# A change to a kernel

A Trainium2 kernel in raw Bass. Each change is traced through the code before it is run; then its result is given, and at the end why.

## The inputs

From the reference program:

~~~python
kernel_name = 'mk_conv_preact_d4_conv_nchw64_r2_9d4c15'
~~~

The reference program's inputs, by name, type and shape:

~~~text
x: float32 [2, 32, 64, 64]
L0_conv_conv_w: float32 [32, 32, 3, 3]
L0_conv_off_w: float32 [18, 32, 3, 3]
L0_conv_off_b: float32 [18]
L0_conv_mask_w: float32 [9, 32, 3, 3]
L0_conv_mask_b: float32 [9]
L0_conv_gamma: float32 [32]
L0_conv_beta: float32 [32]
L1_conv_weight: float32 [32, 32, 1, 1]
L1_conv_alpha_x: float32 []
L1_conv_alpha_w: float32 []
L2_conv_offset_w: float32 [18, 32, 3, 3]
L2_conv_offset_b: float32 [18]
L2_conv_deform_w: float32 [32, 32, 3, 3]
L2_conv_deform_b: float32 [32]
L3_conv_w1: float32 [32, 32]
L3_conv_b1: float32 [32]
L3_conv_w2: float32 [32, 32]
L3_conv_b2: float32 [32]
L3_conv_w3: float32 [32, 32]
L3_conv_b3: float32 [32]
~~~

## The kernel

This version passes the check below. Parts that the changes do not touch are left out, as marked.

~~~python
import concourse.bass as bass
from concourse import mybir
from contextlib import ExitStack
F32 = mybir.dt.float32
BF16 = mybir.dt.bfloat16
I32 = mybir.dt.int32
U32 = mybir.dt.uint32
ALU = mybir.AluOpType
ACT = mybir.ActivationFunctionType
AXIS_X = mybir.AxisListType.X
B, C, H, W = 2, 32, 64, 64
N = H * W
TAPS = 9
P = 128
TILES = N // P
# ... lines 16 to 19 left out
BLK = 512
NBLK = N // BLK
# ... lines 22 to 36 left out
ROW_SETS = BAND_ROWS // 4
DENSE = 3
DENSE_TILES = 11
GATHERED = (TILES - DENSE_TILES, TILES)
FIRST_OF = (0, GATHERED[0])
STEPS = DENSE * TAPS
TILE_AT = {n: i for i, n in enumerate(n for n in range(1, STEPS - 1) if n not in (5, 7, 14, 21))}
PAIRS = TILES // 2
KEY_QUADS = TILES // 4
FIRST_MERGED = 4
MERGED = (PAIRS - FIRST_MERGED) // 2
# ... lines 48 to 53 stand in the diff
FILLS_BESIDE = [[0, 1, 2], [3, 4, 5], [6, 7, 8], [9, 10], [11, 12], [13, 14], [15], []]
SCORED_BESIDE = [0, 0, 0, 4, 8, 8, 12, 0]
FILLS = FIRST_FILLS + NBLK - 2
SCORES, SUMS, FREE, SAMPLES = 0, 4, 5, 7
TOTALS = SAMPLES
HATS = 5
def build(nc, x, off_w, off_b, conv_w, gamma, beta, l1_w, l1_ax, l1_aw, off2_w, off2_b, conv2_w, conv2_b,
          w123, b123, out):
    ctx = ExitStack()
    with ctx:
        def sb(name, shape, dt=F32):
# ... lines 65 to 77 left out
        at = 2 * TAPS * CHUNK
# ... lines 79 to 91 left out
        scratch = sb("scratch", [P, 4096])
        work = sb("probs_and_weighted", [P, 4 * BLK + CORNERS * TAPS * C])
        keys = [work[:, KEY_QUADS * P * b:KEY_QUADS * P * (b + 1)] for b in range(B)]
# ... lines 95 to 98 left out
        q_rep = (y_all[:, 0:N], arena[:, 0:N])
# ... lines 100 to 163 left out
        quad_sums = tile_data[:, N // 2:N // 2 + KEY_QUADS * BLK].rearrange("p (s n) -> p s n", s=KEY_QUADS)
# ... lines 165 to 182 left out
        q_now = flat_quads[:, values + 2 * 4 * BLK:values + 9 * BLK]
# ... lines 184 to 227 left out
        g3_ready = sem("g3_ready"); filled = sem("bank_filled"); high_taken = sem("high_taken"); fill_read = sem("fill_read")
        weights_spread = sem("weights_spread"); rest_cols = sem("rest_columns"); q_ready = sem("q_ready")
# ... lines 230 to 232 left out
        sums_copied = sem("sums_copied"); probs_paired = sem("probs_paired"); quads_summed = sem("quads_summed"); totals_made = sem("totals_made"); totals_copied = sem("totals_copied"); stacked = sem("stacked"); stacks_copied = sem("stacks_copied"); quotient_steps = sem("quotient_steps"); sum_steps = sem("sum_steps"); residuals = sem("residuals_added")
# ... lines 234 to 238 left out
        NM_STEPS, SUM_STEPS = 5, 6
        def lin(n, scale=1, off=0):
            var, step, start = n
            if isinstance(var, int):
                return (var * step + start) * scale + off
            return var * (step * scale) + (start * scale + off)
        def wait(eng, semaphore, value):
            if not isinstance(value, int) or value > 0:
                eng.wait_ge(semaphore, value)
        NORM_0, NORM_BN, NORM_1, NORM_2, NORM_3 = 0, 1, 2, 3, 4
        BOTH = slice(0, B * C)
        IMAGE = [slice(C * b, C * b + C) for b in range(B)]
        def pair_of(i):
            return (i, 1, 0)
        def slot_of(b, pair, u):
            var, step, start = pair
            at = 2 * start + FIRST_OF[b] + u
            if isinstance(var, int):
# ... lines 257 to 273 left out
        def fill_bank(b, n):
            if isinstance(n, tuple):
# ... lines 276 to 280 left out
        FILL_AT = [(NBLK - 2, d) for d in range(1, KEY_QUADS)] + [(NBLK - 1, d) for d in range(KEY_QUADS)]
# ... lines 282 to 287 left out
        def rows_at(value, size=1):
            return slice(value, value + size) if isinstance(value, int) else bass.ds(value, size)
# ... lines 290 to 295 left out
        def quad_write(op, q, d, b, on_scalar=False, y0=0, y1=H):
# ... lines 297 to 302 left out
            if on_scalar:
                return op(dst, src, ACT.Identity, scale=scale, bias=bias)
            return op(dst, src, scale, bias, ALU.mult, ALU.add)
        def taken(b, fills):
            var, stp, start = fills
            if not isinstance(var, int):
                return (var, stp, start - 6 * (b + 1))
            n = start - FILLS * b
            passed = 0 if n <= NBLK else 6
            return (0, 0, start - passed - 6 * b)
        def fill_ahead(b, j):
            var, stp, start = j
            return (var, stp, start + FIRST_FILLS + FILLS * b)
        def before(b, j):
            if b and isinstance(j[0], int) and j[2] == 0:
                return 0, (0, 0, NBLK - 1)
            return b, (j[0], j[1], j[2] - 1)
        def has_totals(b, j):
            return b == 1 and not (isinstance(j[0], int) and j[2] == 0)
# ... lines 322 to 328 stand in the diff
                for b in range(B):
                    here = slice(N // 2 * h, N // 2 * (h + 1))
                    sp.dma_start(x_of[b][:, here], x[b].rearrange("c h w -> c (h w)")[:, here]).then_inc(x_loaded[h], 16)
            sp.dma_start(off_b_row[:, 0, :], off_b).then_inc(bias_loaded, 16)
            sp.dma_start(off_b_row[:, 1, 0:2 * TAPS], off2_b).then_inc(bias_loaded, 16)
            sp.wait_ge(weights_cleared, DEFORMS)
            for d, w in enumerate((off_w, off2_w)):
                for s, (sy, sx, cover) in enumerate(SHIFTS):
                    for dy, dx in cover:
                        q = 2 * dy + dx
                        sp.dma_start(off_w_sb[d][C * q:C * q + C, s, 0:OFFS - TAPS * d],
# ... lines 340 to 357 left out
            for m in range(PAIRS):
# ... lines 359 to 366 left out
                for c0, c1, loaded in ((0, CHUNK, pos_loaded[m % 2]),) if m else ((0, P, first_pos_loaded), (P, CHUNK, pos_loaded[0])):
                    for b in range(B):
                        src = bass.AP(pos_dram[b][h].tensor, (C * g + 1) * BLK + at + c0, [[0, W], [2 * BLK, TAPS], [1, c1 - c0]])
# ... lines 370 to 387 left out
            for m in range(STEPS // 3):
# ... lines 389 to 395 left out
                for taps, loaded in (((0, 1), first_bands), ((1, 3), bands_loaded[0])) if m == 0 else (((0, 3), bands_loaded[m % 2]),):
                    row, held = C * (4 - DENSE + m // 3) + 6 * (m % 3) + 2 * taps[0], taps[1] - taps[0]
                    w = width(3 * m)
                    for k, dst, from_x in ((0, band_x, 1), (2, band_id, 0), (1, band_y, 0)):
                        src = bass.AP(band_dram[k].tensor, (row + from_x) * BLK + BLK - w, [[0, P], [2 * BLK, held], [1, w]])
# ... lines 401 to 406 left out
        def _(pool):
# ... lines 408 to 470 left out
            def gather(table, out, rows, done):
                for k in range(TAPS):
                    pool.indirect_dma_start(
                        out=out[:, k * CORNERS * C:(k + 1) * CORNERS * C], out_offset=None, in_=table,
                        in_offset=bass.IndirectOffsetOnAxis(ap=index_u[:, rows, k:k + 1], axis=0),
                    ).then_inc(done, 16)
            def far_table():
# ... lines 478 to 488 left out
                for b in range(B):
                    for q in range(CORNERS):
                        dy, dx = q // 2, q % 2
                        for y in range(0, H, 8):
                            at = ((y + 1 - dy) * PITCH + 1 - dx) * CORNERS * C + C * q
                            dst = bass.AP(quad_table[0][b].tensor, at,
# ... lines 495 to 499 left out
            for d in range(DEFORMS):
                if d == 0:
                    pool.wait_ge(reach_known, 1)
                    near = pool.value_load(in_reach[0:1, 0:1], min_val=0, max_val=1)
                    with pool.If(near == 0):
# ... lines 505 to 508 left out
                        with pool.Fori(1, TILES) as i:
# ... lines 510 to 518 left out
                for b in range(B):
# ... lines 520 to 524 left out
                    with pool.Fori(1 if b == 0 else 0, GATHERED[b] // SLOTS) as i:
# ... lines 526 to 532 left out
            def sum_probs(j):
                var, stp, start = j
                for s in range(KEY_QUADS):
                    p = (var, KEY_QUADS * stp, KEY_QUADS * start + s)
                    pool.wait_ge(probs_ready, lin(p, 2, 2 * KEY_QUADS * NBLK + 2))
                    wait(pool, quads_summed, lin(p))
                    pool.tensor_tensor(pair_sums, probs[:, s % 2, 0:2 * BLK], probs[:, s % 2, 2 * BLK:4 * BLK], ALU.add)\
                        .then_inc(probs_paired, 1)
                    pool.wait_ge(probs_paired, lin(p, 1, 1))
                    wait(pool, totals_made, lin(j, 2, 0 if s >= 4 else -1))
                    pool.tensor_tensor(quad_sums[:, s, :], pair_sums[:, 0:BLK], pair_sums[:, BLK:2 * BLK], ALU.add)\
# ... lines 544 to 550 stand in the diff
            count, block_count = [0], [0]
            def step(ins):
                count[0] += 1
                ins.then_inc(dve, 1)
                v.wait_ge(dve, count[0])
            def normalise(n, rows, known, gammas=None):
                v.bn_aggr(mv[rows, n, 0:2], known).then_inc(var_ready, 1)
                v.wait_ge(dev_ready, n + 1)
                if gammas is None:
                    step(v.reciprocal(norm[rows, n, 0:1], mv[rows, n, 2:3]))
                    v.scalar_tensor_tensor(norm[rows, n, 1:2], mv[rows, n, 0:1], -1.0, norm[rows, n, 0:1],
# ... lines 562 to 596 left out
            def indices(b):
# ... lines 598 to 601 left out
                mine = slice(FIRST_OF[b], FIRST_OF[b] + GATHERED[b])
# ... lines 603 to 654 left out
            def weigh_rows(n, b, ky):
                v.wait_ge(rows_mixed, lin(n, 3, ky + 1))
                if ky == 0:
                    wait(v, halved[b] if b else l0_samples[b], lin(n))
# ... lines 659 to 665 left out
            def halve_rows(n, b):
                v.wait_ge(weighed[b], lin(n, 3, 3))
                out2 = MIXED[b][:, 0:HALF]
                if b:
                    wait(v, l0_sample_turned[b], lin(n, 1, -1))
                    out2 = halves_1[:, n[2] % 2, :, :].rearrange("p h n -> p (h n)")
                v.tensor_tensor(out2, MIXED[b][:, 0:HALF], MIXED[b][:, HALF:2 * HALF], ALU.add).then_inc(halved[b], 1)
            def sample_rows(n, b):
                v.wait_ge(halved[b], lin(n, 1, 1))
                wait(v, l0_sample_turned[b], lin(n))
# ... lines 676 to 684 left out
            def far_setup():
# ... lines 686 to 694 left out
                for b in range(B):
                    mine = slice(TILES * b, TILES * b + TILES)
# ... lines 697 to 720 left out
            def far_pair(n):
# ... lines 722 to 727 left out
                for b in range(B):
                    v.wait_ge(rows_mixed, lin(n, 3, 3))
                    wait(v, halved[b] if b else l0_samples[b], lin(n))
# ... lines 731 to 744 left out
            def sample_l0():
                near = v.value_load(in_reach[0:1, 0:1], min_val=0, max_val=1)
                with v.If(near == 1):
                    for t in range(4):
                        near_pair((0, 0, t))
                    with v.Fori(1, GROUPS) as g:
# ... lines 751 to 753 left out
                with v.If(near == 0):
# ... lines 755 to 757 left out
                    with v.Fori(1, GROUPS) as g:
# ... lines 759 to 762 left out
            def corner_products(n, weights, corners_of):
                wait(v, samples, lin(n))
# ... lines 765 to 769 left out
            def corner_sums(n, u):
                v.wait_ge(tile_steps, lin(n, 2, 1))
                half = 2 * TAPS * C
                v.tensor_tensor(weighted[:, 0:half], weighted[:, 0:half], weighted[:, half:2 * half], ALU.add)\
                    .then_inc(tile_steps, 1)
                v.wait_ge(tile_steps, lin(n, 2, 2))
                wait(v, turned, lin(n, 1, -1))
                v.tensor_tensor(sampled[:, u, :], weighted[:, 0:half // 2], weighted[:, half // 2:half], ALU.add)\
                    .then_inc(samples, 1)
            def weight_corners(b, pair, u, copied=True):
                var, stp, start = pair
                slot, turn = slot_of(b, pair, u)
                v.wait_ge(gathers[slot], lin(turn, 16 * TAPS, 16 * TAPS))
                own = lin((var, 2 * stp, 2 * start + FIRST_OF[b] + u))
                v.tensor_copy(index_u[:, slot, :], index_f[:, rows_at(own + SLOTS), :].rearrange("p a k -> p (a k)"))
                if copied:
                    wait(v, vals_and_weights, lin(tile_no(b, pair, u)))
# ... lines 787 to 790 left out
            def finish(b, pair, u):
# ... lines 792 to 794 left out
                here = slice(at, at + P) if isinstance(at, int) else bass.ds(at, P)
                v.scalar_tensor_tensor(x_of[b][:, here], psum[IMAGE[b], SAMPLES, 0:P], col[IMAGE[b], 2:3], x_of[b][:, here],
# ... lines 797 to 803 left out
            def place_bands():
# ... lines 805 to 823 left out
                for q in range(4):
                    mine = slice(C * q, C * q + C)
# ... lines 826 to 845 left out
            def finish_dense(i):
# ... lines 847 to 849 left out
                here = slice(BLK * j + BLK - w, BLK * j + BLK)
                v.scalar_tensor_tensor(x_of[0][:, here], psum[0:C, ADDED_BANK, 0:w], col[0:C, 2:3], x_of[0][:, here],
# ... lines 852 to 856 left out
                v.bn_stats(kept[:, 6 * j:6 * j + 6], x_of[0][:, here]).then_inc(finished_stat, 1)
            def dense_and_tiles():
                v.wait_ge(first_weights, 1)
                select_bands(0)
                before = None
                for n in range(STEPS):
                    tile = TILE_AT.get(n)
# ... lines 864 to 877 left out
                    if before is not None:
                        finish(0, pair_of(before // 2), before % 2)
                        if before % 4 == 3:
                            finished_block_stats(0, (0, 0, before // 4))
                        if before == GATHERED[0] - 1:
                            v.wait_ge(outs_read, GATHERED[0])
                            v.wait_ge(dense_read, 1)
                            j, kept = before // 4, stats[IMAGE[0], :, :].rearrange("p j k -> p (j k)")
# ... lines 886 to 891 left out
                    before = tile
                finish_dense(DENSE - 1)
            def add_relu():
                for q in range(4):
                    here = slice(N // 4 * q, N // 4 * (q + 1))
                    v.wait_ge(bn_out, q + 1)
                    v.tensor_tensor(xs[:, here], xs[:, here], ys[:, here], ALU.add).then_inc(relu_added, 1)
# ... lines 899 to 937 left out
            def read_fill(b, n, block=None):
# ... lines 939 to 942 left out
                here = slice(lo, lo + BLK) if isinstance(lo, int) else bass.ds(lo, BLK)
                fills = n if isinstance(n, tuple) else (0, 0, n + FILLS * b)
                bank = psum[:, fill_bank(b, n), :]
                if kind in "qk":
                    v.wait_ge(high_taken, lin(taken(b, fills), 1, 1))
                    if n == 0 and b == 0:
                        v.wait_ge(rest_cols, 1)
                    dst = (qa if kind == "q" else ka)[b][:, here]
# ... lines 951 to 962 left out
            def prepare_image_1(j, s):
# ... lines 964 to 977 left out
                if (j, s) == (NBLK - 1, 0):
                    read_fill(1, FILL_AT.index((NBLK - 2, KEY_QUADS - 1)))
# ... lines 980 to 987 left out
            def negated(b, j):
                q = queries(b, j)
                v.wait_ge(maxed, lin(q, MAXIMA, MAXIMA))
                wait(v, nm_mm, lin(q))
                def spread(k):
                    return neg_max[:, k, :, None].to_broadcast([P, 4, 4])
                ops = [lambda: v.reduce_max(neg_max[:, 0, :], maxes[:, :, :], AXIS_X),
                       lambda: v.tensor_scalar(neg_max[:, 1, :], neg_max[:, 0, :], -1.0, None, ALU.mult),
                       lambda: v.tensor_copy(nm_parts[:, :, :, 0], spread(1)),
                       lambda: v.tensor_tensor(neg_max[:, 2, :], neg_max[:, 1, :], nm_parts[:, :, 0, 0], ALU.subtract),
                       lambda: v.tensor_copy(nm_parts[:, :, :, 1], spread(2))]
                assert len(ops) == NM_STEPS
                for k, op in enumerate(ops):
                    op().then_inc(nm_steps, 1)
                    v.wait_ge(nm_steps, lin(q, NM_STEPS, k + 1))
                v.tensor_tensor(nm_parts[:, :, :, 2], spread(2), nm_parts[:, :, :, 1], ALU.subtract)\
# ... lines 1004 to 1022 stand in the diff
            def quotient_part(b, j, k):
                var, stp, start = j
                total, inverse, quotient = att_sum[:, 0, :], att_sum[0:C, 1, :], att_sum[IMAGE[b], 2, :]
                if k <= 4:
                    v.wait_ge(stacks_copied, lin(j, 1, 1))
                    part_of = slice(P * (k - 1), P * k)
                    v.reciprocal(inverse[:, part_of], att_sum[C:2 * C, 0, part_of]).then_inc(quotient_steps, 1)
                elif k == 5:
                    v.wait_ge(quotient_steps, lin(j, 5, 4))
                    v.tensor_tensor(quotient, total[0:C, :], inverse, ALU.mult).then_inc(quotient_steps, 1)
                else:
                    v.wait_ge(quotient_steps, lin(j, 5, 5))
                    at = lin(j, BLK)
                    here = slice(at, at + BLK) if isinstance(at, int) else bass.ds(at, BLK)
                    v.tensor_tensor(x_of[b][:, here], x_of[b][:, here], quotient, ALU.add).then_inc(x_final, 1)
            def take_queries(b, j):
                if isinstance(j[0], int) and j[2] == 0:
                    v.wait_ge(fill_read, FILLS * b + NBLK + 1)
                wait(v, scored, lin(queries(b, j), 2 * KEY_QUADS))
                at = lin(j, BLK)
                here = slice(at, at + BLK) if isinstance(at, int) else bass.ds(at, BLK)
                v.tensor_copy(q_now, q_rep[b][:, here]).then_inc(q_ready, 1)
            def attend(b, j, first=False, last=False, tiles=False, prepare=None, ahead=False):
                var, stp, start = j
                totalled = has_totals(b, j)
                nxt = (var, stp, start + 1)
                c = 0
                b_next = b
                if last and b == 0:
                    b_next, nxt = 1, (0, 0, 0)
                scored_at = scored_in(b, last, tiles)
                more = sum(scored_at) > 0
                for s in range(KEY_QUADS):
                    if prepare is not None:
                        prepare(s)
                    if tiles and s % 2 == 0 and s:
                        finish(1, *merged_pair(j, s // 2 - 1))
# ... lines 1060 to 1072 stand in the diff
                        read_fill(b, fill_ahead(b, j), (var, stp, start + 2))
                    if tiles and s == KEY_QUADS - 1:
                        finish(1, *merged_pair(j, 3))
                        finished_block_stats(1, (var, stp, start + FIRST_MERGED // 2))
            def attention(b):
                v.wait_ge(residuals, 1 + 4 * b)
                if b == 0:
                    assert MERGED == NBLK - 2
                    attend(b, (0, 0, 0), first=True, tiles=True, ahead=True)
                    with v.Fori(1, MERGED) as j:
                        attend(b, (j, 1, 0), tiles=True, ahead=True)
                    for j in range(MERGED, NBLK):
                        attend(b, (0, 0, j), last=j == NBLK - 1,
                               prepare=lambda s, j=j: prepare_image_1(j, s))
                    read_fill(1, FIRST_FILLS - 2)
                else:
                    read_fill(1, FIRST_FILLS - 1)
                    attend(b, (0, 0, 0), ahead=True)
                    with v.Fori(1, NBLK - 2) as j:
# ... lines 1092 to 1099 stand in the diff
                    v.wait_ge(x_loaded[2 * j // NBLK], 16 * B)
                block_stats(j)
            normalise(NORM_0, BOTH, stats_of_blocks())
            v.wait_ge(quads_cleared, 1)
            some_quads(0)
            for b in range(B):
                take_offsets_0(b)
                row_distances(b)
            for b in range(B):
                row_weights(b)
            copy_image()
# ... lines 1111 to 1157 left out
            take_queries(0, first)
# ... lines 1159 to 1164 left out
        def _(act):
# ... lines 1166 to 1170 left out
            def take_sums():
                for k in range(NBLK):
                    j = 2 * (k % 4) + k // 4
                    act.wait_ge(block_stat, 2 * NBLK + k + 1)
                    act.activation(xs[:, BLK * j:BLK * j + BLK], psum[0:B * C, j, :], ACT.Identity).then_inc(l1_added, 1)
# ... lines 1176 to 1186 left out
            def copy_offsets(b, h):
                act.wait_ge(convs, 2 * b + h + 1)
                act.activation(flat_0[:, b, h, :], psum[:, 2 * b + h, :], ACT.Identity).then_inc(convs_copied, 1)
            def copy_offsets_0(b, h):
                act.wait_ge(l0_convs, 2 * b + h + 1)
                act.activation(flat_0[:, b, h, :], psum[:, 2 * b + h, :], ACT.Identity).then_inc(l0_copied, 1)
# ... lines 1193 to 1196 left out
            def copy_image():
                act.wait_ge(img_turned, B)
                for m in range(2):
                    act.activation(img_t[:, 2 * C + BLK * m:2 * C + BLK * (m + 1)], psum[:, 4 + m, :], ACT.Identity)\
                        .then_inc(img_ready, 1)
            def hats_y(b):
                mine = slice(TILES * TAPS * b, TILES * TAPS * (b + 1))
# ... lines 1204 to 1228 left out
            def take_vals(n, b):
                act.wait_ge(l0_sample_turned[b], n + 1)
                act.activation(vals[:, b, :], psum[0:3 * C, TURN_BANK[b], 0:TAP3], ACT.Identity).then_inc(l0_vals[b], 1)
            def take_outs(n):
                act.wait_ge(l0_outs, n + 1)
                act.activation(g2[:, P * n:P * n + P], psum[0:B * C, OUT_BANK, TAP3:TAP3 + P], ACT.Identity)\
# ... lines 1235 to 1244 left out
            def rows(b):
                if b:
                    act.wait_ge(rows_stored[1][b - 1], 48)
                for g in range(9):
                    act.wait_ge(rows_turned, 9 * b + g + 1)
                    m = min(4, QTILES - 4 * g)
                    act.activation(quad_rows[:, 4 * g:4 * g + m, :].rearrange("p t e -> p (t e)"),
                                   psum[:, ROW_BANK + (9 * b + g) % 4, 0:m * P], ACT.Identity).then_inc(rows_copied, 1)
            def take_weights(n):
                return act.activation(tile_weights, corner_w[:, rows_at(n), :].rearrange("p a k -> p (a k)"), ACT.Identity)
            def tile(b, pair, u, ahead=True):
                n = tile_no(b, pair, u)
                act.wait_ge(turned, lin(n, 1, 1))
                last = act.activation(vals[:, half_of(b, u), :], psum[0:3 * C, SAMPLES, 0:3 * P], ACT.Identity)
# ... lines 1259 to 1261 left out
            def copy_bands():
                for j in range(BAND_PAIRS):
                    act.wait_ge(bands_turned, j + 1)
                    width = BAND_ROWS * C
                    halves = [(slice(0, P), width)] if j < BAND_PAIRS - 1 else \
                        [(slice(0, W), width), (slice(W, P), width - 2 * C)]
                    for part_of, width in halves:
                        last = act.activation(band_img[part_of, j, 0:width], psum[part_of, TURNED_BANK + j, 0:width],
                                              ACT.Identity)
# ... lines 1271 to 1293 left out
            def copy_parts(i):
                act.wait_ge(band_convs, TAPS * (i + 1))
                w = width(TAPS * i)
                act.activation(conv_parts[:, 0:w], psum[0:3 * C, PARTS_BANK, 0:w], ACT.Identity).then_inc(parts_copied, 1)
            def dense_and_tiles():
# ... lines 1299 to 1304 left out
                for n in range(STEPS):
                    hats_of_bands(n + 2, n + 1)
                    if TILE_AT.get(n - 1) is not None:
                        before = TILE_AT[n - 1]
                        tile(0, pair_of(before // 2), before % 2, ahead=before + 1 < GATHERED[0])
# ... lines 1310 to 1312 left out
            def l1_normed():
# ... lines 1314 to 1316 left out
                for q in range(2, 4):
                    act.activation(l1_normed_q[C * q:C * q + C, 1, :], x_of[1][:, N // 4 * q:N // 4 * (q + 1)], ACT.Identity,
# ... lines 1319 to 1325 left out
            def take_fill(b, n, block=None):
# ... lines 1327 to 1332 left out
                here = slice(lo, lo + BLK) if isinstance(lo, int) else bass.ds(lo, BLK)
                fills = n if isinstance(n, tuple) else (0, 0, n + FILLS * b)
                bank = psum[:, fill_bank(b, n), :]
                act.wait_ge(filled, lin(fills, 1, 1))
                if kind == "q":
                    act.activation(q_rep[b][:, here], bank, ACT.Identity)
                act.activation((qa if kind == "q" else ka)[b][:, here], bank, ACT.Identity).then_inc(high_taken, 1)
            def l3_residual():
                act.wait_ge(g3_ready, 1)
                act.activation(x_of[0], x_of[0], ACT.Identity, scale=one_more[IMAGE[0], :],
                               bias=norm[IMAGE[0], NORM_3, 1:2]).then_inc(residuals, 1)
            def prepare_image_1(j, s):
# ... lines 1345 to 1347 left out
                for k in range(4):
                    quarter = slice(N // 4 * k, N // 4 * (k + 1))
                    if (j, s) == (NBLK - 2, 1 + k // 2):
                        act.wait_ge(norm_ready, n + 1)
                        act.wait_ge(filled, FILLS)
                        act.activation(g2[0:C, quarter], x_of[1][:, quarter], ACT.Identity, scale=norm[rows, n, 0:1],
                                       bias=norm[rows, n, 1:2]).then_inc(g3_ready, 1)
                if (j, s) in FILL_AT:
                    take_fill(1, FILL_AT.index((j, s)))
                if j == NBLK - 1 and 3 <= s < 7:
                    quarter = slice(N // 4 * (s - 3), N // 4 * (s - 2))
                    act.wait_ge(g3_ready, 5)
                    act.activation(x_of[1][:, quarter], x_of[1][:, quarter], ACT.Identity, scale=one_more[rows, :],
                                   bias=norm[rows, n, 1:2]).then_inc(residuals, 1)
            def copy_sums(b, j):
                var, stp, start = j
# ... lines 1364 to 1369 stand in the diff
                act.wait_ge(summed, lin((var, stp, start + NBLK), KEY_QUADS, KEY_QUADS))
                act.activation(att_groups[:, 0, :], psum[:, SUMS, :], ACT.Identity).then_inc(sums_copied, 1)
            def copy_totals(j):
                act.wait_ge(totals_made, lin(j, 2, 2))
# ... lines 1374 to 1379 stand in the diff
                act.wait_ge(nm_mm, lin((var, stp, start + NBLK * b), 1, 1))
                act.activation(nm_row[:, :], psum[:, FREE, :], ACT.Identity).then_inc(nm_rows, 1)
            def attend(b, j, first=False, last=False, tiles=False, prepare=None, ahead=False):
                var, stp, start = j
                totalled = has_totals(b, j)
                for s in range(KEY_QUADS):
# ... lines 1386 to 1392 stand in the diff
                                       psum[:, SCORES + 2 * h:SCORES + 2 * h + 2, :].rearrange("p a n -> p (a n)"),
                                       ACT.Exp).then_inc(probs_ready, 1)
                    if s == 0 and not first and not totalled:
# ... lines 1396 to 1401 stand in the diff
                        maxima_row(*((1, (0, 0, 0)) if last else (b, (var, stp, start + 1))))
                    if prepare is not None:
                        prepare(s)
                    if tiles and s % 2 == 0:
                        tile(1, *merged_pair(j, s // 2))
            def attention(b):
                if b == 0:
                    act.preload_act_table(ACT.Exp)
                    attend(b, (0, 0, 0), first=True, tiles=True, ahead=True)
                    with act.Fori(1, MERGED) as j:
                        attend(b, (j, 1, 0), tiles=True, ahead=True)
                    for j in range(MERGED, NBLK):
                        attend(b, (0, 0, j), last=j == NBLK - 1, prepare=lambda s, j=j: prepare_image_1(j, s))
                else:
                    take_fill(1, FIRST_FILLS - 1)
                    attend(b, (0, 0, 0), ahead=True)
                    with act.Fori(1, NBLK - 2) as j:
# ... lines 1419 to 1428 stand in the diff
            mask(0)
            act.wait_ge(consts_made, 2)
            hats_y(0)
            mask(1)
            hats_y(1)
            distances_x(0)
            hats_x(0)
            copy_image()
            distances_x(1)
            hats_x(1)
            sample_l0()
# ... lines 1440 to 1443 left out
            for q in range(4):
                here = slice(N // 4 * q, N // 4 * (q + 1))
                act.activation(ys[:, here], g2[:, here], ACT.Relu, scale=bn_affine[:, 0:1], bias=bn_affine[:, 1:2])\
# ... lines 1447 to 1473 left out
        def _(pe):
# ... lines 1475 to 1511 left out
            def mix_rows(n, ky):
# ... lines 1513 to 1521 left out
                for kx in range(3):
                    for b in range(B):
                        rows = slice(W * b, W * b + W)
# ... lines 1525 to 1527 left out
            def turn_0(n, b):
# ... lines 1529 to 1533 left out
                for g in range(3):
                    turned_to, part_of = psum[0:3 * C, TURN_BANK[b], P * g:P * g + P], slice(3 * C * g, 3 * C * g + 3 * C)
# ... lines 1536 to 1576 left out
            def rows(b):
                if b:
                    pe.wait_ge(bands_copied, BAND_PAIRS)
                for g in range(9):
                    wait(pe, rows_copied, 9 * b + g - 3)
# ... lines 1582 to 1585 left out
            def turn(b, pair, u):
                n = tile_no(b, pair, u)
                pe.wait_ge(samples, lin(n, 1, 1))
                wait(pe, outs_read, lin(n))
# ... lines 1590 to 1600 left out
            def turn_bands():
                by_corner = ident[:, :].rearrange("p (q c) -> p q c", q=CORNERS)
                pe.wait_ge(rows_copied, 9)
                for j in range(BAND_PAIRS):
                    for band in (2 * j, 2 * j + 1):
                        part_of = slice(W * (band % 2), W * (band % 2) + W)
# ... lines 1607 to 1638 left out
            def dense_and_tiles():
# ... lines 1640 to 1643 left out
                before = None
                for n in range(STEPS):
# ... lines 1646 to 1649 left out
                    if before is not None:
                        turn(0, pair_of(before // 2), before % 2)
                    mix_bands(n, 2)
                    if before is not None:
                        convolve(0, pair_of(before // 2), before % 2)
                    if n % TAPS == 0 and n:
                        add_parts(n // TAPS - 1)
                    before = TILE_AT.get(n)
# ... lines 1658 to 1665 left out
            def l1_products(b, k):
# ... lines 1667 to 1671 left out
                for h in range(2):
                    here = slice(BLK * h, BLK * h + BLK)
                    for q in range(4):
                        mine = slice(C * q, C * q + C)
                        last = pe.matmul(psum[IMAGE[b], 2 * q + h, :], l1_sb[mine, k, :], src[mine, b, here],
# ... lines 1677 to 1679 left out
            def fill(b, n, block=None):
# ... lines 1681 to 1683 left out
                fills = n if isinstance(n, tuple) else (0, 0, n + FILLS * b)
                bank = fill_bank(b, n)
                if b or isinstance(n, tuple):
# ... lines 1687 to 1689 left out
                if kind in "qk":
                    lo = lin(block, BLK)
                    here = slice(lo, lo + BLK) if isinstance(lo, int) else bass.ds(lo, BLK)
                    last = pe.matmul(psum[:, bank, :], w_rep[:, 0 if kind == "q" else 1, :, :].rearrange("p r c -> p (r c)"),
                                     g2[0:C + 1, here], start=True, stop=True)
# ... lines 1695 to 1714 left out
            def score_chunks(b, j, chunks):
                var, stp, start = j
                n = (var, stp * MAXIMA, (start + NBLK * b) * MAXIMA)
                for c in chunks:
                    wait(pe, maxed, lin(n, 1, c - 1))
                    at = lin((var, 4 * stp, 4 * start + c // NBLK), P)
                    tile_of_q = slice(at, at + P) if isinstance(at, int) else bass.ds(at, P)
                    lo = BLK * (c % NBLK)
                    pe.matmul(psum[:, FREE + c % 2, :], qa[b][:, tile_of_q], ka[b][:, lo:lo + BLK],
                              start=True, stop=True).then_inc(chunk_scored, 1)
            def turn_maxima(b, j):
                var, stp, start = j
                pe.wait_ge(nm_ready, lin((var, stp, start + NBLK * b), 1, 1))
                for t in range(4):
                    last = pe.matmul(psum[:, FREE, P * t:P * t + P], nm_parts[:, t, :, :].rearrange("p r k -> p (r k)"),
                                     ident_h[:, :], start=True, stop=True)
                last.then_inc(nm_mm, 1)
            def weigh(b, j, s, half):
# ... lines 1733 to 1739 stand in the diff
                    if half:
                        last.then_inc(summed, 1)
                    return
                for h in range(2):
                    i = 2 * half + h
                    last = pe.matmul(psum[2 * C * h:2 * C * h + 2 * C, SUMS, :], f3[b][:, 4 * s + i, :],
                                     probs[:, s % 2, BLK * i:BLK * i + BLK], start=s == 0 and half == 0,
                                     stop=s == KEY_QUADS - 1 and half == 1)
                if half:
                    last.then_inc(summed, 1)
            def add_totals(j, late):
                pe.wait_ge(quads_summed, lin(j, KEY_QUADS, 8 if late else 4))
                for g in range(4):
                    last = pe.matmul(psum[C * g:C * g + C, TOTALS, :], ones[:, 0:C], quad_sums[:, 4 * late + g, :],
                                     start=not late, stop=bool(late))
                last.then_inc(totals_made, 1)
            def stack_groups(j):
                var, stp, start = j
                pe.wait_ge(sums_copied, lin((var, stp, start + NBLK), 1, 1))
                pe.wait_ge(totals_copied, lin(j, 1, 1))
                for k in range(2):
                    last = pe.matmul(psum[C * k:C * k + C, TOTALS, :], stack[:, :], att_groups[:, k, :], start=True, stop=True)
                last.then_inc(stacked, 1)
            def attend(b, j, first=False, last=False, tiles=False, prepare=None, ahead=False):
                var, stp, start = j
                totalled = has_totals(b, j)
                nxt = (var, stp, start + 1)
                b_next = b
                if last and b == 0:
                    b_next, nxt = 1, (0, 0, 0)
                scored_at = scored_in(b, last, tiles)
                more = sum(scored_at) > 0
                c = 0
                for s in range(KEY_QUADS):
                    n = (var, KEY_QUADS * stp, KEY_QUADS * (start + NBLK * b) + s)
                    wait(pe, probs_ready, lin(n, 2))
                    if s == 0:
                        pe.wait_ge(q_ready, lin((var, stp, start + NBLK * b), 1, 1))
                    for i in range(4):
                        mine = slice(C * i, C * i + C)
                        pe.matmul(psum[:, SCORES + i, :], keys[b][mine, P * s:P * s + P], q_now[mine, :],
# ... lines 1781 to 1783 left out
                    for i in range(4):
                        mine = slice(C * i, C * i + SPLITS)
# ... lines 1786 to 1789 left out
                    if m and c == 0:
                        if b_next != b:
                            pe.wait_ge(fill_read, FILLS + NBLK + 1)
                        else:
                            pe.wait_ge(fill_read, lin(j, 1, FILLS * b + FIRST_FILLS) if b or tiles else FILLS)
                    earlier = (b, j, s - 1) if s else (*before(b, j), KEY_QUADS - 1)
                    weighing = s > 0 or not first
                    ready = min(m, 2)
                    half_way = ready if b or tiles and s % 2 == 0 else max(ready, m // 2 + ready // 2)
                    cuts = [c, c + ready, c + half_way, c + m]
                    score_chunks(b_next, nxt, range(cuts[0], cuts[1]))
                    if ahead and s == KEY_QUADS - 1:
                        pe.wait_ge(maxed, lin((var, stp, start + 1 + NBLK * b), MAXIMA, MAXIMA))
                        fill(b, fill_ahead(b, j), (var, stp, start + 2))
                    if s == 1:
                        wait(pe, sums_copied, lin((var, stp, start + NBLK * b)))
# ... lines 1806 to 1812 stand in the diff
                    if tiles and s % 2 == 1:
# ... lines 1814 to 1827 stand in the diff
                if b == 0:
                    pe.wait_ge(fill_read, FIRST_FILLS)
                    attend(b, (0, 0, 0), first=True, tiles=True, ahead=True)
                    with pe.Fori(1, MERGED) as j:
                        attend(b, (j, 1, 0), tiles=True, ahead=True)
                    for j in range(MERGED, NBLK):
                        attend(b, (0, 0, j), last=j == NBLK - 1, prepare=lambda s, j=j: prepare_image_1(j, s))
                else:
                    pe.wait_ge(fill_read, FILLS + FIRST_FILLS - 1)
                    fill(1, FIRST_FILLS - 1)
                    attend(b, (0, 0, 0), ahead=True)
                    with pe.Fori(1, NBLK - 2) as j:
                        attend(b, (j, 1, 0), ahead=True)
                    attend(b, (0, 0, NBLK - 2))
# ... lines 1842 to 1849 stand in the diff
            offsets_0(1, 0)
            turn_offsets_0(0)
            offsets_0(1, 1)
            turn_offsets_0(1)
            for b in range(B):
                turn_image(b)
            turn_reach()
            sample_l0()
            add_x()
            for k in range(2):
                for b in range(B):
# ... lines 1861 to 1867 left out
            for t in range(2 * FIRST_MERGED):
                turn(1, pair_of(t // 2), t % 2)
# ... lines 1870 to 1881 left out
                score_chunks(0, first, chunks)
# ... lines 1883 to 1915 left out
~~~

## The check

Each version is built for the chip and then run in the instruction-level simulator with its race detector on. The run must end, and the outputs must be finite and agree with the reference within bounds. A version can fail by a data race, a semaphore race, a deadlock, NaN or inf, wrong values, a read of memory that it has not written, or a refusal by the build. The simulator fills memory that was never written with NaN and refuses most reads of bytes that still belong to an earlier tile. The race detector takes semaphore waits and drains, with what follows from them, as order. Queue order serves between TensorE's matmuls and transposes, except in the row-tile case below; on another engine it does not order a compute instruction's write after an earlier compute instruction's read, whatever the distance. It also counts as data races, when nothing orders them, two engines on one PSUM bank and 32-partition quadrant, reads included; two matmuls from different row tiles of one tiling mode into one bank and quadrant; and two Pool instructions in which different Q7 cores both read or both write the same 16 partitions, the cores being counted from each operand's start partition. A wait on an engine's compute instruction covers its earlier compute instructions. Most reads of SBUF or PSUM bytes last written under another tensor's name are refused, padding included.

## Change 1, to the kernel above

~~~diff
--- before.py
+++ after.py
@@ -48,6 +48,7 @@
 MAXIMA = 32
 SCORED = [4, 5, 5, 5, 5, 4, 4, 0]
 MERGED_SCORED = [3, 7, 3, 7, 3, 6, 3, 0]
+VALUES_SCORED = [4, 5, 4, 5, 4, 5, 5, 0]
 LAST_SCORED = [0, 0, 6, 7, 7, 7, 5, 0]
 NONE_SCORED = [0] * 8
 FIRST_FILLS = 16
@@ -322,7 +323,7 @@
         def scored_in(b, last, tiles):
             if last:
                 return LAST_SCORED if b == 0 else NONE_SCORED
-            return MERGED_SCORED if tiles else SCORED
+            return MERGED_SCORED if tiles else VALUES_SCORED if b else SCORED
         @block.sync
         def _(sp):
             for h in range(2):
@@ -544,7 +545,7 @@
                         .then_inc(quads_summed, 1)
             pool.wait_ge(outs_read, sum(GATHERED))
             sum_probs((0, 0, 0))
-            with pool.Fori(1, NBLK) as j:
+            with pool.Fori(1, NBLK - 1) as j:
                 sum_probs((j, 1, 0))
         @block.vector
         def _(v):
@@ -1004,19 +1005,20 @@
                     .then_inc(nm_ready, 1)
             def sum_part(b, j, k):
                 q = queries(b, j)
+                turn = (0, 0, NBLK) if b else q
                 total, inverse, quotient = att_sum[:, 0, :], att_sum[0:C, 1, :], att_sum[IMAGE[b], 2, :]
                 if k == 0:
                     v.wait_ge(sums_copied, lin(q, 1, 1))
                     v.tensor_tensor(total, att_halves[:, 0, :], att_halves[:, 1, :], ALU.add).then_inc(sum_steps, 1)
-                    v.wait_ge(sum_steps, lin(q, SUM_STEPS, 1))
+                    v.wait_ge(sum_steps, lin(turn, SUM_STEPS, 1))
                 elif k <= 4:
                     part_of = slice(P * (k - 1), P * k)
                     v.reciprocal(inverse[:, part_of], att_sum[C:2 * C, 0, part_of]).then_inc(sum_steps, 1)
                 elif k == 5:
-                    v.wait_ge(sum_steps, lin(q, SUM_STEPS, 5))
+                    v.wait_ge(sum_steps, lin(turn, SUM_STEPS, 5))
                     v.tensor_tensor(quotient, total[0:C, :], inverse, ALU.mult).then_inc(sum_steps, 1)
                 else:
-                    v.wait_ge(sum_steps, lin(q, SUM_STEPS, 6))
+                    v.wait_ge(sum_steps, lin(turn, SUM_STEPS, 6))
                     at = lin(j, BLK)
                     here = slice(at, at + BLK) if isinstance(at, int) else bass.ds(at, BLK)
                     v.tensor_tensor(x_of[b][:, here], x_of[b][:, here], quotient, ALU.add).then_inc(x_final, 1)
@@ -1060,13 +1062,14 @@
                     if tiles and s % 2 == 0:
                         weight_corners(1, *merged_pair(j, s // 2))
                         sum_corners(1, *merged_pair(j, s // 2))
-                    for k in {5: (1, 2), 6: (3, 4), 7: (5, 6)}.get(s, ()) if totalled else ():
-                        quotient_part(*before(b, j), k)
                     largest(b_next, nxt, range(c, c + scored_at[s]))
                     c += scored_at[s]
                     if s == KEY_QUADS - 1 and more:
-                        take_queries(b_next, nxt)
+                        if b == 0:
+                            take_queries(b_next, nxt)
                         negated(b_next, nxt)
+                    for k in {5: (1, 2), 6: (3, 4), 7: (5, 6)}.get(s, ()) if totalled else ():
+                        quotient_part(*before(b, j), k)
                     if s and not first and not totalled:
                         sum_part(*before(b, j), s - 1)
                     if ahead and s == KEY_QUADS - 1:
@@ -1092,8 +1095,8 @@
                         attend(b, (j, 1, 0), ahead=True)
                     attend(b, (0, 0, NBLK - 2))
                     attend(b, (0, 0, NBLK - 1), last=True)
-                    for k in range(1, 7):
-                        quotient_part(b, (0, 0, NBLK - 1), k)
+                    for k in range(7):
+                        sum_part(b, (0, 0, NBLK - 1), k)
                     v.wait_ge(x_final, NBLK * B)
             for j in range(NBLK):
                 if j % (NBLK // 2) == 0:
@@ -1364,6 +1367,11 @@
                 act.wait_ge(summed, lin((var, stp, start + NBLK * b), KEY_QUADS, KEY_QUADS))
                 act.activation(att_halves[:, 0, :], psum[0:2 * C, SUMS, :], ACT.Identity)
                 act.activation(att_halves[:, 1, :], psum[2 * C:4 * C, SUMS, :], ACT.Identity).then_inc(sums_copied, 1)
+            def take_queries(b, j):
+                at = lin(j, BLK)
+                here = slice(at, at + BLK) if isinstance(at, int) else bass.ds(at, BLK)
+                act.wait_ge(high_taken, lin(taken(b, fill_ahead(b, j)), 1, -1))
+                act.activation(q_now, q_rep[b][:, here], ACT.Identity).then_inc(q_ready, 1)
             def copy_groups(j):
                 var, stp, start = j
                 act.wait_ge(sum_steps, SUM_STEPS * NBLK)
@@ -1374,6 +1382,7 @@
                 act.activation(att_groups[:, 1, :], psum[:, TOTALS, :], ACT.Identity).then_inc(totals_copied, 1)
             def copy_stacks(j):
                 act.wait_ge(stacked, lin(j, 1, 1))
+                wait(act, quotient_steps, lin(j, 5))
                 act.activation(att_sum[:, 0, :], psum[0:2 * C, TOTALS, :], ACT.Identity).then_inc(stacks_copied, 1)
             def maxima_row(b, j):
                 var, stp, start = j
@@ -1386,7 +1395,8 @@
                     n = (var, KEY_QUADS * stp, KEY_QUADS * (start + NBLK * b) + s)
                     wait(act, summed, lin(n, 1, -1))
                     if b:
-                        wait(act, probs_paired, lin((var, KEY_QUADS * stp, KEY_QUADS * start + s), 1, -1))
+                        paired = lin((var, KEY_QUADS * stp, KEY_QUADS * start + s), 1, -1)
+                        wait(act, probs_paired, min(paired, KEY_QUADS * (NBLK - 1)) if last else paired)
                     for h in range(2):
                         act.wait_ge(scored, lin(n, 2, h + 1))
                         act.activation(probs[:, s % 2, 2 * BLK * h:2 * BLK * (h + 1)],
@@ -1396,6 +1406,8 @@
                         copy_sums(*before(b, j))
                     if totalled and s in (0, 2, 4):
                         (copy_groups, copy_totals, copy_stacks)[s // 2](before(b, j)[1])
+                    if b and not last and s == KEY_QUADS - 1:
+                        take_queries(b, (var, stp, start + 1))
                     if ahead and s == KEY_QUADS - 1:
                         take_fill(b, fill_ahead(b, j), (var, stp, start + 2))
                     if s == KEY_QUADS - 1 and sum(scored_in(b, last, tiles)) > 0:
@@ -1419,10 +1431,7 @@
                         attend(b, (j, 1, 0), ahead=True)
                     for j in range(NBLK - 2, NBLK):
                         attend(b, (0, 0, j), last=j == NBLK - 1)
-                    copy_groups((0, 0, NBLK - 1))
-                    copy_totals((0, 0, NBLK - 1))
-                    act.wait_ge(quotient_steps, 5 * (NBLK - 1))
-                    copy_stacks((0, 0, NBLK - 1))
+                    copy_sums(b, (0, 0, NBLK - 1))
             other_quads(0, lambda: copy_offsets_0(0, 0))
             copy_offsets_0(0, 1)
             copy_offsets_0(1, 0)
@@ -1733,7 +1742,7 @@
                 var, stp, start = j
                 n = (var, KEY_QUADS * stp, KEY_QUADS * (start + NBLK * b) + s)
                 pe.wait_ge(probs_ready, lin(n, 2, half + 1))
-                if b:
+                if b and not (isinstance(var, int) and start == NBLK - 1):
                     for i in range(4) if half else ():
                         last = pe.matmul(psum[C * i:C * i + C, SUMS, :], f3[b][:, 4 * s + i, 0:C],
                                          probs[:, s % 2, BLK * i:BLK * i + BLK], start=s == 0, stop=s == KEY_QUADS - 1)
@@ -1806,7 +1815,17 @@
                     for half in range(2):
                         if weighing:
                             weigh(*earlier, half)
-                        score_chunks(b_next, nxt, range(cuts[1 + half], cuts[2 + half]))
+                        third = min(cuts[1 + half] + 1, cuts[2 + half])
+                        score_chunks(b_next, nxt, range(cuts[1 + half], third))
+                        if half and totalled and s == 1:
+                            add_totals(before(b, j)[1], 1)
+                        if half and totalled and s == 3:
+                            stack_groups(before(b, j)[1])
+                        if half and b and not last and s == 5:
+                            if totalled:
+                                pe.wait_ge(stacks_copied, lin(j))
+                            add_totals(j, 0)
+                        score_chunks(b_next, nxt, range(third, cuts[2 + half]))
                     c += m
                     if tiles and s % 2 == 0:
                         turn(1, *merged_pair(j, s // 2))
@@ -1814,14 +1833,6 @@
                         convolve(1, *merged_pair(j, s // 2))
                     if prepare is not None:
                         prepare(s)
-                    if totalled and s == 1:
-                        add_totals(before(b, j)[1], 1)
-                    if totalled and s == 3:
-                        stack_groups(before(b, j)[1])
-                    if b and s == 5:
-                        if totalled:
-                            pe.wait_ge(stacks_copied, lin(j))
-                        add_totals(j, 0)
                     if s == KEY_QUADS - 1 and more:
                         turn_maxima(b_next, nxt)
             def attention(b):
@@ -1842,8 +1853,6 @@
                     attend(b, (0, 0, NBLK - 1), last=True)
                     for half in range(2):
                         weigh(b, (0, 0, NBLK - 1), KEY_QUADS - 1, half)
-                    add_totals((0, 0, NBLK - 1), 1)
-                    stack_groups((0, 0, NBLK - 1))
             first = (0, 0, 0)
             offsets_0(0, 0)
             offsets_0(0, 1)
~~~

### Trace

1. The diff by hunk.
- `VALUES_SCORED` is added and `scored_in` returns it for image 1, non-last. It shapes chunk counts on banks FREE and FREE+1.
- Pool: `Fori(1, NBLK - 1)`, so `sum_probs` stops at block 6. It touches `probs_paired`, `quads_summed`.
- `sum_part`: `turn = (0, 0, NBLK) if b else q` in the `sum_steps` waits.
- Vector `attend`: `take_queries` runs only for b == 0, and `quotient_part` moves after `largest`/`negated`.
- Vector tail: seven `sum_part(1, block 7)` replace `quotient_part`.
- Act: new `take_queries` (q_rep to q_now, `q_ready`); `copy_stacks` waits `quotient_steps`; the `probs_paired` wait is capped when last; the tail is `copy_sums`.
- PE: `weigh` uses the image-0 form for block 7; `add_totals`/`stack_groups` move inside half 1 between chunks, and the early `add_totals` is dropped for last; the tail's two calls are gone.

2. Chunk counts. 4+5+4+5+4+5+5+0 = 32 = MAXIMA. PE and Vector both use `scored_in`. For b=1, m=5: ready=2, half_way=2, cuts = c, c+2, c+2, c+5. Half 0: third = min(c+3, c+2) = c+2, both ranges empty. Half 1: third = c+3, ranges c+2..c+3 and c+3..c+5. For m=0, third = c and all are empty. Image 0 with m=7: the split ranges join to the old one. Every chunk is issued once, in order.

3. Pool. Block 7 has no pool work. Blocks 0..6 give `probs_paired` = 56 and `quads_summed` = 56. Late `add_totals` for block 6 waits lin(6,8,8) = 56: met. `totals_made` ends at 14; pool's largest wait is 2·6 = 12, met by block 5's late totals in attend 6 at s=1.

4. Does Act overwrite `probs` too early in block 7? s=0 waits min(55,56)=55, covering block 6, s=6 (slot 0). s=1 waits 56, covering s=7 (slot 1). From s=2 the last pool reader of each slot is already covered; PE readers are covered by `wait(act, summed, lin(n, 1, -1))`, since the last block's weighing still increments `summed` at half 1.

5. PE weighing of block 7. At s=0 of attend 7, `earlier` is block 6, s=7: old form, into `C*i` slices. At s=1 `wait(pe, sums_copied, ...)` is 15: image 0 gives 8, `copy_groups` for 0..6 gives 7. So the SUMS bank has been read before `start=s == 0 and half == 0` matmuls write partitions 0:64 and 64:128. Half 0 uses i=0,1 with start; half 1 adds i=2,3. The result is the `att_halves` format. In `Fori`, var is not an int, so the test leaves those on the old form.

6. What does this form read? `f3[b][:, 4 * s + i, :]` now covers the columns above C for image 1, where the denominator's ones must stand. The lines that write `f3` are left out. The slice `0:C` in the old b path shows image 1's rows are wider than C, but not who fills the rest. No printed line shows those columns unwritten.

7. Act tail. `copy_sums(1, 7)` waits `summed` lin(15,8,8) = 128, the last weigh's increment. `sums_copied` becomes 16, and `sum_part` k=0 waits lin((0,0,15),1,1) = 16. If `att_halves` shares bytes with `att_groups`, PE's last read of them (`stack_groups(6)`, s=3) precedes the instruction behind `summed`=128.

8. `sum_steps`. Image 0 makes 8·6 = 48, the last six in attend(1,0). Block 7 of image 1: k=0 makes 49, wait 8·6+1 = 49; four reciprocals make 53, wait 53; k=5 makes 54, wait 54. `copy_groups` waits 48, already passed. `x_final`: 8+7+1 = 16 = `NBLK * B`.

9. Vector write-after-read on `att_sum`. k=0 writes `total`, which `quotient_part(6)` k≤5 read: k=6 waited `quotient_steps` 35, covering them. k=5 writes `quotient`, read by `quotient_part(6)` k=6: the own wait on `sum_steps` 49 follows that read and covers it. Act's `copy_stacks(6)` write was waited for at 7. The k=5 inputs both start at partition 0; k=6's at 32.

10. `quotient_part` now follows `negated`, so PE's `nm` chain no longer orders it before Act's next `copy_stacks`. The new wait is lin(j,5): block 0 gives 0, met at once; block 1 needs 5, from attend 1's s=7; block 6 needs 30. It covers all reads of `att_sum[:, 0, :]`. Could it hang? At attend j, s=4, it needs Vector's s=7 of attend j-1, whose inputs come from attend j-1 alone. Image 0's reads are covered by `sum_steps` 48.

11. `q_ready`. Vector gives 1 at the start, 7 in image 0, 1 on the last attend: 9. Act gives 7 in attends 0..6: 16. PE waits 9..16. Act's tenth increment comes after `scored` of attend(1,0), which PE issues after waiting for 9, so the two engines' increments are ordered.

12. `q_now`. Act at s=7 has waited `scored` 2n+2 for s=7, so PE's reads of the block are done. The next PE read waits `q_ready`. The source `q_rep[1]` was written by Act itself, so ScalarE needs a completion wait. `fill_ahead(1, m)` = m+38; `taken` subtracts 12, giving m+26; with -1, m+25. m=1: 26 = 16 + 8 keys + queries 0 and 1. m=2 (register j=1): j+39-12-1 = 27, met by attend 0's fill. m=7: 32, met by attend 5's fill. The increment is on the `qa` copy after the `q_rep` copy, so it covers both. An SBUF-to-SBUF copy is legal on ScalarE.

13. Removed Vector waits on `scored`: the printed writes after it include `nm_parts` (guarded by `nm_mm`), `neg_max`, `att_sum` and `x_of`, none read by the score matmuls. Does PE lose an order through `q_ready`? Chunk 1 waits `maxed` for all earlier maxima, chunk 0 follows `fill_read`, and turning waits `nm_ready`. Lines 1781 to 1783, before the maxima-row matmul, are left out.

14. Moved PE calls. Late totals at s=1 wait for pool, whose inputs are block j-1's. `stack_groups` at s=3 waits `sums_copied` and `totals_copied`, from Act at s=0 and s=2. At s=5, `pe.wait_ge(stacks_copied, lin(j))` needs Act's s=4. Vector's s=5 `largest` now precedes its wait on `stacks_copied`, so chunk waits form no cycle. Bank 7 is rewritten only after Act's copies. Block 7 makes no totals, consistent on PE, Act and Pool.

15. Weighing. Counts, buffers and banks agree at the first, middle and last trips. The riskiest new access is Act's read of its own `q_rep`, closed by `act.wait_ge(high_taken, lin(taken(b, fill_ahead(b, j)), 1, -1))`. The remaining doubt is the unseen fill of image 1's upper `f3` columns. The forecast is a pass.

Verdict before the run: it passes the check (chance of passing: 81 in 100).

### Result

The version passed the check. It also gave the right result on a Trainium2 chip.

## Why change 1 passed

A near version failed with a data race:

~~~text
RaceCondition: Single-core race (core 0)
WRITE(scratch) without proper synchronization with prior op READ(scratch) which is DVE instruction #1652, but this WRITE is only synchronized with DVE instructions through #1651.
Prior Instruction I-4273 : DVE TensorTensor wait:S[quotient_steps]>=29 out=[dt.float32@scratch_set+132096:[[4096, 32], [1, 512]]] in=[dt.float32@scratch_set:[[4096, 32], [1, 512]], dt.float32@scratch_set+512:[[4096, 32], [1, 512]]] op=AluOpType.mult  update:S[quotient_steps]++1
[cut]
~~~

From that version to this one:

~~~diff
--- before.py
+++ after.py
@@ -1383,4 +1383,5 @@
             def copy_stacks(j):
                 act.wait_ge(stacked, lin(j, 1, 1))
+                wait(act, quotient_steps, lin(j, 5))
                 act.activation(att_sum[:, 0, :], psum[0:2 * C, TOTALS, :], ACT.Identity).then_inc(stacks_copied, 1)
             def maxima_row(b, j):
~~~

The change most easily breaks in `att_sum[:, 0, :]`. Vector's `quotient_part` k=5 reads it, and Act's next `copy_stacks` overwrites it. The passing kernel ran `quotient_part` before `negated`, so `nm_ready`, `turn_maxima` and Act's wait on `nm_mm` in `maxima_row` covered the read. Its tail also had `act.wait_ge(quotient_steps, 5 * (NBLK - 1))`. The change puts the read behind `negated` and removes the tail.

In attends 2 to 6 of image 1, the next block's chunks still carry an order: PE waits on `maxed`, and Act waits on later score matmuls. The last attend has `NONE_SCORED`, so it has no such chunks. Only `wait(act, quotient_steps, lin(j, 5))` orders block 5's read before `copy_stacks` of block 6, which needs 30.

The near version lacks that line. Its message names a `mult` waiting `quotient_steps` >= 29 and raising it to 30, which is k=5 of block 5. The write is covered only through #1651, likely the last `nm_parts` subtract. The message does not print the writer; it is likely `copy_stacks((0, 0, 6))` at s=4 of the last attend.

The deciding rule, from the check's text and the message: a write on another engine needs waits that cover the earlier read. A chip run without the line is not run.

The trace in hindsight. Step 10 decided it: it saw that `quotient_part` had moved behind `negated`, that the `nm` chain no longer covered its reads, and that the new wait supplies 5 for block 1 and 30 for block 6. It did not say that only the last attend, with no chunks, depends on the line.

Step 15 ranked Act's read of `q_rep` as the riskiest access, while the near run shows the `att_sum` overwrite failing.

Step 6 rested on the left-out writes of `f3`, step 12 on the left-out fill kinds, step 13 on the left-out lines before the maxima-row matmul, and step 9's partition of `x_of[1]` on left-out lines. The pass settles the doubt about `f3`'s upper columns for this run.

To carry over. When a reader is moved behind the increment that used to cover it, check the next overwrite in every trip, above all the last one, where the work that carried another order may be absent.
